# A change to a kernel

A Trainium2 kernel in raw Bass for eight cores. Each change is traced through the code before it is run; then its result is given, and at the end why.

## The inputs

The reference program's inputs, by name, type and shape, before any split over the cores:

~~~text
L0_attn_x: float32 [8, 2048, 1024]
L0_attn_ln_g: float32 [1024]
L0_attn_ln_b: float32 [1024]
L0_attn_Wx: float32 [1024, 1024]
L0_attn_Ww: float32 [1024, 1024]
L0_attn_bw: float32 [1024]
L0_attn_Wk: float32 [1024, 1024]
L0_attn_Wv: float32 [1024, 1024]
L0_attn_Wr: float32 [1024, 1024]
L0_attn_Wo: float32 [1024, 1024]
L0_ffn_ln_gamma: float32 [1024]
L0_ffn_ln_beta: float32 [1024]
L0_ffn_fc1_q: int32 [1024, 4096]
L0_ffn_fc1_scales: float32 [8, 4096]
L0_ffn_fc1_bias: float32 [4096]
L0_ffn_fc2_q: int32 [4096, 1024]
L0_ffn_fc2_scales: float32 [32, 1024]
L0_ffn_fc2_bias: float32 [1024]
~~~

## The kernel

This version passes the check below. Parts that the changes do not touch are left out, as marked.

~~~python
import itertools
import numpy as np
import ml_dtypes
from contextlib import ExitStack
import concourse.bass as bass
import concourse.mybir as mybir
from concourse.bass_utils import run_bass_kernel_spmd
F32 = mybir.dt.float32
F16 = mybir.dt.float16
BF16 = mybir.dt.bfloat16
I32 = mybir.dt.int32
AF = mybir.ActivationFunctionType
ALU = mybir.AluOpType
D = 1024
NH = 16
L = 128
W = 32
NSUB = 4
EPS = 1e-5
KSL = 8
T = 2048
NCH = T // L
KT_OFF = [0, 32, 96, 192]
KT_SZ = [32, 64, 96, 128]
R_C = 320
DEL_C = 448
EPS_C = 449
ES_C = 450
NE = 454
EST = 456
def build_constants():
    ind = np.triu(np.ones((L, L), np.float32))
    zero = np.zeros(L, np.float32)
    U = np.zeros((L, NE), np.float32)
    for i in range(NSUB):
        ref = ind[:, i * W - 1] if i else zero
        for s in range(KT_SZ[i]):
            U[:, KT_OFF[i] + s] = ind[:, s] - ref
        for t in range(i * W, (i + 1) * W):
            U[:, R_C + t] = ref - ind[:, t]
        U[:, ES_C + i] = -ref
    U[:, DEL_C] = -ind[:, 127]
    U[:, EPS_C] = ind[:, 95] - ind[:, 127]
    msk = (np.arange(L)[:, None] <= np.arange(L)[None, :]).astype(np.float32)
    return dict(c_U=U.astype(np.float16), c_MSK=msk.astype(ml_dtypes.bfloat16),
                c_ID=np.eye(128, dtype=np.float32).astype(ml_dtypes.bfloat16))
PRE = [("K", i) for i in range(8)] + [("Z", i) for i in range(4)] + [("R", i) for i in range(4)]
def slot_fill(s):
    p = s // 2 + 1
    blks = [("V", 2 * s), ("V", 2 * s + 1)]
    if s == 0:
        blks += [("R", 4 + j) for j in range(4)]
    if 0 < s and s + 1 < NCH:
        blks += [("Z", 2 * s + 2), ("Z", 2 * s + 3)]
    if 1 < s and p < NCH // 2:
        blks += [("K" if s % 2 == 0 else "R", 4 * p + j) for j in range(4)]
    return [blks[i:i + 1] for i in range(8)]
FILL = [slot_fill(s) for s in range(NCH)]
ORDER = list(PRE)
for _s in range(NCH):
    if _s:
        ORDER += [("O", 2 * _s - 2), ("O", 2 * _s - 1)]
    ORDER += [blk for pt in FILL[_s] for blk in pt]
ORDER += [("O", 2 * NCH - 2), ("O", 2 * NCH - 1)]
BLK_N = {blk: n for n, blk in enumerate(ORDER)}
NPB = 4
NDQ = 48
NQ2E = NDQ - 32
XT = [[s + 4] if s + 4 < NCH else [] for s in range(NCH)]
DQ_N = [0] + [3] * 11 + [4] * 3 + [3]
DQ = [list(range(sum(DQ_N[:s]), sum(DQ_N[:s + 1]))) for s in range(NCH)]
def build():
    nc = bass.Bass("TRN2", target_bir_lowering=False,
                   dynamic_dma_scratch_size=2048)
    ctx = ExitStack()
    def din(name, shape, dt=F32):
        return nc.dram_tensor(name, shape, dt, kind="ExternalInput").ap()
    x = din("x", [T, D])
    gc, bc = din("gc", [128, KSL]), din("bc", [128, KSL])
    g2c, b2c, b1c = din("g2c", [128, KSL]), din("b2c", [128, KSL]), din("b1c", [128, 32])
    bw = din("bw", [D])
    WxT, Ww = din("WxT", [D, D]), din("Ww", [D, D])
    Wk, Wv, Wr, Wo = (din(n, [D, D]) for n in ("Wk", "Wv", "Wr", "Wo"))
    q1, s1 = din("q1", [D, 4096], I32), din("s1", [8, 4096])
    q2, s2, b2f = din("q2", [4096, D], I32), din("s2", [32, D]), din("b2f", [D])
    c_U = din("c_U", [L, NE], F16)
    c_MSK, c_ID = din("c_MSK", [L, 128], BF16), din("c_ID", [128, 128], BF16)
    out = nc.dram_tensor("out", [T, D], F32, kind="ExternalOutput").ap()
    def dram(name, shape, dt):
        return nc.dram_tensor(name, shape, dt, kind="Internal").ap()
    u_d = dram("u_d", [T, D], F32)
    xn2_d = dram("xn2_d", [T, D], BF16)
    w1_d = dram("w1_d", [128, 32 * D], BF16)
    w2_d = dram("w2_d", [128, 32 * D], BF16)
    s1b_d = dram("s1b_d", [8, 4096], BF16)
    s2b_d = dram("s2b_d", [32, D], BF16)
    ARENA = (nc.sbuf_bytes_remaining - 64) & ~31
    arena = nc.alloc_sbuf_tensor("arena", [128, ARENA], mybir.dt.uint8)
    abase = nc.lookup_mloc(arena).addr
    at = [abase]
    def sb(name, shape, dt):
        o = at[0]
        at[0] = (o + int(np.prod(shape[1:])) * mybir.dt.size(dt) + 31) & ~31
        assert at[0] <= abase + ARENA, (name, at[0] - abase)
        return nc.alloc_sbuf_tensor_at(name, shape, dt, offset=o)
    gcol, bcol = sb("gcol", [128, KSL], F32), sb("bcol", [128, KSL], F32)
    g2col, b2col = sb("g2col", [128, KSL], F32), sb("b2col", [128, KSL], F32)
    b1col = sb("b1col", [128, 32], F32)
    m3c = sb("m3c", [128, 4 * NCH], F32)
    bn1, bn2, bn3 = (sb(f"bn{i}", [128, 12], F32) for i in (1, 2, 3))
    mv1 = [sb(f"mv1{i}", [128, 4], F32) for i in range(2)]
    rs1 = [sb(f"rs1{i}", [128, 2], F32) for i in range(2)]
    mv2 = [sb(f"mv2{i}", [128, 4], F32) for i in range(2)]
    mv3 = [sb(f"mv3{i}", [128, 4], F32) for i in range(2)]
    rs2 = [sb(f"rs2{i}", [128, 1], F32) for i in range(2)]
    nm3 = [sb(f"nm3{i}", [128, 1], F32) for i in range(2)]
    bnst = sb("bnst", [128, 2 * 12], F32)
    mv = sb("mv", [128, 2 * 2], F32)
    rs = sb("rs", [128, 2 * 4], F32)
    nhalf = sb("nhalf", [128, 2], F32)
    cU = sb("cU", [128, NE], F16)
    msk = sb("msk", [128, 128], BF16)
    idn = sb("idn", [128, 128], BF16)
    bwrow = sb("bwrow", [128, D + 128], BF16)
    ones = bwrow[0:1, D:D + 128]
    sc2 = sb("sc2", [128, D], BF16)
    wbase = at[0]
    wK, wR, wM, wV = (sb(n, [128, KSL * D], BF16) for n in ("wK", "wR", "wM", "wV"))
    hbase = at[0]
    vtm = [sb(f"vtm{i}", [128, D], BF16) for i in range(2)]
    ebase = at[0]
    Eb = [sb(f"Eb{i}", [128, KSL, EST], BF16) for i in range(2)]
    ktil = sb("ktil", [128, KSL, 320], BF16)
    rtil = sb("rtil", [128, KSL, 128], BF16)
    rt0 = sb("rt0", [128, KSL, 128], BF16)
    pev = [sb(f"pev{i}", [128, D], BF16) for i in range(2)]
    eend = at[0]
    xn_fm = [None] * 3
    xn_fm[1] = sb("xn_fm1", [128, KSL, 256], BF16)
    xbase = at[0]
    xn_fm[2] = sb("xn_fm2", [128, KSL, 256], BF16)
    xn_fm[0] = sb("xn_fm0", [128, KSL, 256], BF16)
    dbase = at[0]
    xb = [sb(f"xb{i}", [128, D], F32) for i in range(2)]
    zs = [sb(f"zs{i}", [128, 512], F32) for i in range(2)]
    rz = [sb(f"rz{i}", [128, 512], F32) for i in range(1)]
    xn_tm = sb("xn_tm", [128, D], BF16)
    kfm = [sb(f"kfm{i}", [128, KSL, 256], BF16) for i in range(2)]
    rfm = [sb(f"rfm{i}", [128, KSL, 256], BF16) for i in range(2)]
    spb = [sb(f"spb{i}", [128, D], F16) for i in range(2)]
    khtm = sb("khtm", [128, D], BF16)
    S = [sb(f"S{i}", [128, 512], BF16) for i in range(2)]
    Sd = sb("Sd", [128, 512], F32)
    Sa = sb("Sa", [128, 512], F32)
    yfm = [sb(f"yfm{i}", [128, D], BF16) for i in range(2)]
    dqw = [sb(f"dqw{i}", [128, D], BF16) for i in range(2)]
    wO = sb("wO", [128, KSL * D], BF16)
    dend = at[0]
    qbase = at[0]
    dqi = [sb(f"dqi{i}", [128, D], I32) for i in range(3)]
    obase = at[0]
    sc1 = sb("sc1", [128, 4 * D], BF16)
    rbase = at[0]
    xr = [sb(f"xr{i}", [128, D], F32) for i in range(3)]
    xn2b = sb("xn2b", [128, D], BF16)
    xn2f = [sb(f"xn2f{i}", [128, D], BF16) for i in range(2)]
    NRA, NRB = 6, 6
    at[0] = ebase
    wsa = [sb(f"wsa{i}", [128, D], F32) for i in range(NRA)]
    assert at[0] <= eend
    at[0] = qbase
    wsb = [sb(f"wsb{i}", [128, D], F32) for i in range(3)]
    at[0] = rbase
    wsb += [sb(f"wsb{i + 3}", [128, D], F32) for i in range(3)]
    xq = [nc.alloc_sbuf_tensor_at(f"xq{i}", [128, D], F32, offset=nc.lookup_mloc(rfm[i]).addr)
          for i in range(2)]
    at[0] = wbase
    fw1 = sb("fw1", [128, 32 * D], BF16)
    assert at[0] == hbase
    fh = sb("fh", [128, 32 * 512], BF16)
    assert at[0] <= xbase
    at[0] = xbase
# ... lines 183 to 198 left out
    up = nc.alloc_psum_tensor("up", [128, 1024], F32).ap()
    op = nc.alloc_psum_tensor("op", [128, 512], F32).ap()
    pb = [nc.alloc_psum_tensor(f"pb{i}", [128, 512], F32).ap() for i in range(NPB)]
    tb = nc.alloc_psum_tensor("tb", [128, 512], F32).ap()
# ... lines 203 to 205 left out
    def sem(name):
        return ctx.enter_context(nc.semaphore(name))
# ... lines 208 to 247 left out
    def x_home(c):
        if c in (2, 3):
            return xq[c - 2], 1, d_xq[c - 2]
        return xb[c % 2], (c // 2 if c >= 4 else 1), d_x[c % 2]
    def sync_prog(e):
        def x_load(c):
            dst, _, done = x_home(c)
            if c >= 4:
                e.wait_ge(s_xn, 1 + (c - 4) if c < 6 else c - 1)
            e.dma_start(out=dst[:, :], in_=x[L * c:L * (c + 1), :]).then_inc(done, 16)
        def wk_load(n):
            if n >= NRA:
                e.wait_ge(s_ck, n - NRA + 1)
            e.dma_start(out=wsa[n % NRA][:, :],
                        in_=Wk[128 * n:128 * (n + 1), :]).then_inc(d_wa[n % NRA], 16)
        def ww_load(n):
            h, j = n // 4, n % 4
            r = 8 + n
            if r - NRA < 8:
                e.wait_ge(s_ck, r - NRA + 1)
            else:
                e.wait_ge(s_cw, r - NRA - 7)
            e.dma_start(out=wsa[r % NRA][:, :].rearrange("q (a f) -> q a f", a=2),
                        in_=Ww[256 * j:256 * (j + 1), 512 * h:512 * (h + 1)].rearrange(
                            "(a q) f -> q a f", q=128)).then_inc(d_wa[r % NRA], 16)
        def wb_load(n):
            if n >= NRB:
                e.wait_ge(s_cp, n - NRB + 1)
            src = (WxT, Wr, Wv, Wo)[n // 8]
            e.dma_start(out=wsb[n % NRB][:, :],
                        in_=src[128 * (n % 8):128 * (n % 8 + 1), :]).then_inc(d_wb[n % NRB], 16)
# ... lines 279 to 348 left out
    def attn_stores(e, c):
        e.wait_ge(s_u, 2 * (c + 1))
        e.dma_start(out=u_d[L * c:L * (c + 1), :], in_=xr[c % 3][:, :]).then_inc(d_u[c % 3], 16)
        e.wait_ge(s_x2f, c + 1)
        e.dma_start(out=xn2_d[L * c:L * (c + 1), :],
                    in_=xn2f[c % 2][:, :]).then_inc(d_n[c % 2], 16)
    def dq_load(e, t):
        if t < 32:
            blk, j = t // 8, t % 8
            src = q1[128 * j:128 * (j + 1), 1024 * blk:1024 * (blk + 1)]
        else:
            src = q2[128 * (t - 32):128 * (t - 31), :]
        e.dma_start(out=dqi[t % 3][:, :], in_=src).then_inc(d_dqi[t % 3], 16)
    def dq_store(e, t):
        dst = w1_d if t < 32 else w2_d
        e.wait_ge(s_dq, t + 1)
        e.dma_start(out=dst[:, D * (t % 32):D * (t % 32 + 1)],
                    in_=dqw[t % 2][:, :]).then_inc(d_dqw[t % 2], 16)
        if t + 3 < NDQ:
            dq_load(e, t + 3)
    def fx_load(e, g):
        for j in range(4):
            c = 4 * g + j
            e.dma_start(out=fxn2[g % 2][:, :].rearrange("q (s t) -> q s t", s=KSL)
                        [:, :, 128 * j:128 * (j + 1)],
                        in_=xn2_d[L * c:L * (c + 1), :].rearrange(
                            "q (s t) -> q s t", s=KSL)).then_inc(d_fx[g % 2][j], 16)
    def w1_load(e, b):
        for t in range(2):
            e.wait_ge(d_dqw[t], 16 * 4 * (b + 1))
        e.dma_start(out=fw1[:, 8192 * b:8192 * (b + 1)],
                    in_=w1_d[:, 8192 * b:8192 * (b + 1)]).then_inc(d_w1[b], 16)
    def q2_load(e, m):
        e.dma_start(out=q2i[m % NQ2][:, :],
                    in_=q2[128 * (NQ2E + m):128 * (NQ2E + m + 1), :]).then_inc(d_q2[m % NQ2], 16)
    def u_load(e, c):
        e.dma_start(out=fu[c % 3][:, :],
                    in_=u_d[L * c:L * (c + 1), :]).then_inc(d_mi[c % 3], 16)
    def sync_ffn(e):
# ... lines 388 to 409 left out
        for b in range(3):
            e.wait_ge(d_u[b], 16 * (6 if b == 0 else 5))
        for b in range(2):
            e.wait_ge(d_n[b], 16 * 8)
# ... lines 414 to 431 left out
    def tensor_prog(e):
# ... lines 433 to 448 left out
        tensor_xT(e, 3)
        for blk in PRE[4:8]:
            tensor_block(e, blk)
        for k in range(KSL):
            e.wait_ge(s_cp, k + 1)
# ... lines 454 to 473 left out
        e.wait_ge(s_Mev, 16)
        for blk in PRE[8:]:
            tensor_block(e, blk)
        for s in range(NCH):
            tensor_slot(e, s)
        tensor_ffn(e)
    def tensor_xT(e, c):
        e.wait_ge(s_xn, c + 1)
        if 0 < c < 5:
            e.wait_ge(s_xnf, c)
        if c >= 5:
            e.wait_ge(s_S, c - 4)
        for k in range(KSL):
            ins = e.transpose(tbb[:, 128 * k:128 * (k + 1)], xn_tm[:, 128 * k:128 * (k + 1)],
                              idn[:, :])
        ins.then_inc(s_tx, 1)
    def tensor_block(e, blk):
        kd, idx = blk
        n = BLK_N[blk]
        bank = pb[n % NPB]
        if n >= NPB:
            pk, pi = ORDER[n - NPB]
            e.wait_ge(s_free[pk], pi + 1)
        if kd == "O":
            c, h = idx // 2, idx % 2
            e.wait_ge(s_y, 2 * c + 2)
            if idx == 0:
                e.wait_ge(s_cp, 26)
                e.wait_ge(s_co, 6)
            for k in range(KSL):
                ins = e.matmul(bank, yfm[c % 2][:, 128 * k:128 * (k + 1)],
                               wO[:, D * k + 512 * h:D * k + 512 * (h + 1)], start=(k == 0),
                               stop=(k == KSL - 1), skip_group_check=True)
        elif kd in "ZV":
            c, h = idx // 2, idx % 2
            w = wM if kd == "Z" else wV
            e.wait_ge(s_xnf, c + 1)
            if kd == "Z" and idx == 0:
                e.wait_ge(s_bw, 2)
            if kd == "V" and idx == 0:
                e.wait_ge(s_cp, 24)
            xs = xn_fm[(c // 2) % 3]
            t0 = 128 * (c % 2)
            for k in range(KSL):
                ins = e.matmul(bank, xs[:, k, t0:t0 + 128],
                               w[:, D * k + 512 * h:D * k + 512 * (h + 1)], start=(k == 0),
                               stop=(k == KSL - 1 and kd == "V"), skip_group_check=True)
            if kd == "Z":
                ins = e.matmul(bank, ones, bwrow[0:1, 512 * h:512 * (h + 1)], start=False,
                               stop=True, skip_group_check=True)
        else:
            p, m = idx // 4, idx % 4
            w = wK if kd == "K" else wR
            e.wait_ge(s_xnf, 2 * p + 2)
            if kd == "R" and idx == 0:
                e.wait_ge(s_cp, 16)
            for q in range(2):
                f0 = 128 * (2 * m + q)
                for k in range(KSL):
                    ins = e.matmul(bank[:, 256 * q:256 * (q + 1)], w[:, D * k + f0:D * k + f0 + 128],
                                   xn_fm[p % 3][:, k, :], start=(k == 0), stop=(k == KSL - 1),
                                   skip_group_check=True)
        ins.then_inc(s_mm[kd], 1)
    def tensor_E(e, c, sl):
        if sl < 2:
            if c:
                e.wait_ge(s_pe, 2 * c)
        else:
            e.wait_ge(s_E, 8 * c + sl - 1)
        e.wait_ge(s_sp, 2 * c + 1 + sl // 4)
        e.matmul(up[:, 512 * (sl % 2):512 * (sl % 2) + NE], spb[c % 2][:, 128 * sl:128 * (sl + 1)],
                 cU[:, :], start=True, stop=True, skip_group_check=True).then_inc(s_Emm, 1)
    def tensor_P(e, c, hh):
        e.wait_ge(s_kt, 8 * c + 4 * (hh + 1))
        e.wait_ge(s_rt, 2 * c + hh + 1)
        if hh:
            e.wait_ge(s_pe, 2 * c + 1)
        else:
            e.wait_ge(s_E, 8 * c + 8)
        for i in range(NSUB):
            sr = KT_SZ[i]
            for q in range(4):
                sl = 4 * hh + q
                for u in range(2):
                    ins = e.matmul(up[0:sr, 512 * u + 128 * q + 32 * i:512 * u + 128 * q + 32 * i + 32],
                                   ktil[64 * u:64 * u + 64, sl, KT_OFF[i]:KT_OFF[i] + sr],
                                   rtil[64 * u:64 * u + 64, sl, 32 * i:32 * i + 32],
                                   start=True, stop=True, skip_group_check=True)
        ins.then_inc(s_P, 1)
    def tensor_PV(e, c, hh):
        e.wait_ge(s_r0, 2 * c + hh + 1)
        if c or hh:
            e.wait_ge(s_y, 2 * c + hh)
        if c:
            e.wait_ge(s_S, c)
        e.wait_ge(s_v, 2 * c + 2)
        for q in range(4):
            sl = 4 * hh + q
            for u in range(2):
                e.matmul(op[64 * u:64 * u + 64, 128 * q:128 * (q + 1)],
                         S[c % 2][64 * u:64 * u + 64, 64 * sl:64 * (sl + 1)],
                         rt0[64 * u:64 * u + 64, sl, :], start=(q == 0), stop=False,
                         skip_group_check=True)
        e.wait_ge(s_pe, 2 * c + hh + 1)
        for q in range(4):
            sl = 4 * hh + q
            for u in range(2):
                h = 2 * sl + u
                ins = e.matmul(op[64 * u:64 * u + 64, 128 * q:128 * (q + 1)],
                               vtm[c % 2][:, 64 * h:64 * (h + 1)],
                               pev[hh][:, 512 * u + 128 * q:512 * u + 128 * (q + 1)],
                               start=False, stop=(q == 3), skip_group_check=True)
        ins.then_inc(s_PV, 1)
    def tensor_kT(e, c):
        if c:
            e.wait_ge(s_x2f, c)
        elif XT[c]:
            e.wait_ge(s_xnf, XT[c][0] + 1)
        for k in range(KSL):
            ins = e.transpose(tbb[:, 128 * k:128 * (k + 1)], ktil[:, k, 192:320], idn[:, :])
        ins.then_inc(s_tk, 1)
    def tensor_sadd(e, c):
        e.wait_ge(s_kh, c + 1)
        for h in range(NH):
            ins = e.matmul(tb[64 * (h % 2):64 * (h % 2) + 64, 64 * (h // 2):64 * (h // 2) + 64],
                           khtm[:, 64 * h:64 * (h + 1)], vtm[c % 2][:, 64 * h:64 * (h + 1)],
                           start=True, stop=True, skip_group_check=True)
        ins.then_inc(s_sa, 1)
    def tensor_x2T(e, c):
        e.wait_ge(s_x2, c + 1)
        if c == NCH - 1:
            e.wait_ge(s_x2f, c)
        elif XT[c + 1]:
            e.wait_ge(s_xnf, XT[c + 1][0] + 1)
        else:
            e.wait_ge(s_S, c + 1)
        for k in range(KSL):
            ins = e.transpose(tbb[:, 128 * k:128 * (k + 1)], xn2b[:, 128 * k:128 * (k + 1)],
                              idn[:, :])
        ins.then_inc(s_tx2, 1)
    def tensor_slot(e, s):
        def fill(i):
            for blk in FILL[s][i]:
                tensor_block(e, blk)
        tensor_E(e, s, 0)
        tensor_E(e, s, 1)
        if s:
            tensor_block(e, ("O", 2 * s - 2))
            tensor_block(e, ("O", 2 * s - 1))
        tensor_E(e, s, 2)
        tensor_E(e, s, 3)
        fill(0)
        tensor_E(e, s, 4)
        tensor_E(e, s, 5)
        fill(1)
        tensor_E(e, s, 6)
        tensor_E(e, s, 7)
        fill(2)
        for c in XT[s]:
            tensor_xT(e, c)
        fill(3)
        tensor_P(e, s, 0)
        fill(4)
        tensor_PV(e, s, 0)
        tensor_P(e, s, 1)
        if s:
            tensor_x2T(e, s - 1)
        fill(5)
        tensor_PV(e, s, 1)
        if s + 1 < NCH:
            tensor_kT(e, s)
        fill(6)
        if s + 1 < NCH:
            tensor_sadd(e, s)
        fill(7)
    def tensor_ffn(e):
        e.wait_ge(s_pe, 2 * NCH)
        for g in range(4):
            fx = fxn2[g % 2]
            for n in range(32):
                N = 32 * g + n
                if N == 2:
                    tensor_block(e, ("O", 2 * NCH - 2))
                    tensor_block(e, ("O", 2 * NCH - 1))
                    e.wait_ge(s_y, 2 * NCH)
                if N == 12:
                    tensor_x2T(e, NCH - 1)
                if N >= 3:
                    e.wait_ge(s_silu, N - 2)
                if g == 0 and n % 8 == 0:
                    e.wait_ge(d_w1[n // 8], 16)
                for k in range(KSL):
                    if n == 0:
                        e.wait_ge(s_fx, KSL * g + k + 1)
                    c0 = 8192 * (n // 8) + 1024 * k + 128 * (n % 8)
                    ins = e.matmul(f1b[N % 3], fw1[:, c0:c0 + 128],
                                   fx[:, 512 * k:512 * (k + 1)], start=(k == 0),
                                   stop=(k == KSL - 1), skip_group_check=True)
                ins.then_inc(s_f1, 1)
            if g == 0:
                e.wait_ge(s_v, 2 * NCH)
                e.wait_ge(s_u, 2 * NCH)
            for j in range(4):
                for hf in range(2):
                    i = 2 * (4 * g + j) + hf
                    if i >= 4:
                        e.wait_ge(s_t, i - 3)
                    for k in range(32):
                        if j == 0 and hf == 0:
                            e.wait_ge(s_silu, 32 * g + k + 1)
                        if i == 0 and k < NQ2E and k % 4 == 0:
                            e.wait_ge(d_w2[k // 4], 16)
                        if i == 0 and k >= NQ2E:
                            e.wait_ge(s_dq, NDQ + k - NQ2E + 1)
                        ins = e.matmul(pb[i % 4], fh[:, 512 * k + 128 * j:512 * k + 128 * (j + 1)],
                                       fw2[:, D * k + 512 * hf:D * k + 512 * (hf + 1)],
                                       start=(k == 0), stop=(k == 31), skip_group_check=True)
                    ins.then_inc(s_f2, 1)
    def vector_prog(e):
        e.memset(ones, 1.0).then_inc(s_init, 1)
        e.memset(nhalf[:, :], -0.5).then_inc(s_init, 1)
        e.memset(S[0][:, :], 0.0).then_inc(s_init, 1)
        vector_ln1(e, 0)
        for c in range(3):
            vector_ln1(e, c + 1)
            vector_xnf(e, c)
        vector_xnf(e, 3)
        e.wait_ge(d_bw, 32)
        for h in range(2):
            e.tensor_copy(out=bwrow[0:1, 512 * h:512 * (h + 1)],
                          in_=zs[h][0:1, :]).then_inc(s_bw, 1)
        for n in range(8):
            h, j = n // 4, n % 4
            r = 8 + n
            e.wait_ge(d_wa[r % NRA], 16 * (r // NRA + 1))
            e.tensor_copy(out=wV[:, 2 * D * j:2 * D * (j + 1)].rearrange("q (a f) -> q a f", a=2)
                          [:, :, 512 * h:512 * (h + 1)],
                          in_=wsa[r % NRA][:, :].rearrange("q (a f) -> q a f", a=2)).then_inc(s_cw, 1)
        vector_ln1(e, 4)
        for blk in PRE:
            vector_block(e, blk)
        for s in range(NCH):
            vector_slot(e, s)
        vector_ln2(e, NCH - 1)
        vector_u(e, NCH - 1)
        for m in range(4):
            vector_dequant2(e, m)
        vector_x2f(e, NCH - 1)
        for m in range(4, 32 - NQ2E):
            vector_dequant2(e, m)
        vector_ffn(e)
    def vector_ln1(e, c):
        m = mv1[c % 2]
        xt, n, landed = x_home(c)
        e.wait_ge(landed, 16 * n)
        for h in range(2):
            e.bn_stats(out=bn1[:, 6 * h:6 * h + 6],
                       in_=xt[:, 512 * h:512 * (h + 1)]).then_inc(s_b1, 1)
        e.wait_ge(s_b1, 3 * c + 2)
        if c >= 2:
            e.wait_ge(s_p1, 2 * (c - 1))
        e.bn_aggr(out=m[:, 0:2], in_=bn1[:, :]).then_inc(s_b1, 1)
        e.wait_ge(s_b1, 3 * c + 3)
        e.tensor_scalar(out=m[:, 2:3], in0=m[:, 1:2], scalar1=(1.0 + EPS), scalar2=EPS * EPS,
                        op0=ALU.mult, op1=ALU.add).then_inc(s_v1, 1)
    def vector_xnf(e, c):
        p = c // 2
        t0 = 128 * (c % 2)
        e.wait_ge(s_tx, c + 1)
# ... lines 743 to 750 left out
        ins.then_inc(s_xnf, 1)
    def vector_block(e, blk):
        kd, idx = blk
        bank = pb[BLK_N[blk] % NPB]
        c, h = idx // 2, idx % 2
        if kd == "Z":
            e.wait_ge(s_zl, idx + 1)
            if c >= 2:
                e.wait_ge(s_Emm, 8 * (c - 1))
            e.scalar_tensor_tensor(out=spb[c % 2][:, 512 * h:512 * (h + 1)], in0=bank, scalar=0.0,
                                   in1=zs[idx % 2][:, :], op0=ALU.max,
                                   op1=ALU.add).then_inc(s_sp, 1)
    def vector_kt(e, c, hh):
        p, t0 = c // 2, 128 * (c % 2)
        a, b = 4 * hh, 4 * hh + 4
        Ec = Eb[c % 2]
        e.wait_ge(s_E, 8 * c + b)
        e.wait_ge(s_k, 4 * p + 2 * (hh + 1))
        e.wait_ge(s_r, 4 * p + 2 * (hh + 1))
        if c:
            e.wait_ge(s_P, 2 * c - 1 + hh)
            if hh == 0:
                e.wait_ge(s_tk, c)
                e.wait_ge(s_r0, 2 * c)
        for i in range(NSUB):
            e.tensor_mul(out=ktil[:, a:b, KT_OFF[i]:KT_OFF[i] + KT_SZ[i]],
                         in0=kfm[p % 2][:, a:b, t0:t0 + KT_SZ[i]],
                         in1=Ec[:, a:b, KT_OFF[i]:KT_OFF[i] + KT_SZ[i]]).then_inc(s_kt, 1)
        e.tensor_mul(out=rtil[:, a:b, :], in0=rfm[p % 2][:, a:b, t0:t0 + 128],
                     in1=Ec[:, a:b, R_C:R_C + 128]).then_inc(s_rt, 1)
    def vector_pe(e, c, hh):
        e.wait_ge(s_P, 2 * c + hh + 1)
        if c:
            e.wait_ge(s_PV, 2 * c - 1 + hh)
        e.tensor_tensor(out=pev[hh][:, :].rearrange("q (n t) -> q n t", t=128),
                        in0=up.rearrange("q (n t) -> q n t", t=128),
                        in1=msk[:, :].unsqueeze(1).broadcast_to([128, 8, 128]),
                        op=ALU.mult).then_inc(s_pe, 1)
    def vector_state(e, c):
        e.wait_ge(s_sa, c + 1)
        e.tensor_tensor(out=Sa[:, :].rearrange("q (s n) -> q s n", n=64),
                        in0=tb.rearrange("q (s n) -> q s n", n=64),
                        in1=Eb[c % 2][:, :, EPS_C:EPS_C + 1].broadcast_to([128, KSL, 64]),
                        op=ALU.mult).then_inc(s_Sa, 1)
        e.wait_ge(s_Sa, c + 1)
        e.wait_ge(s_Sd, c + 1)
        if c:
            e.wait_ge(s_PV, 2 * c)
        e.tensor_add(out=S[(c + 1) % 2][:, :], in0=Sd[:, :], in1=Sa[:, :]).then_inc(s_S, 1)
    def vector_ln2(e, c):
        m = mv2[c % 2]
        for h in range(2):
            e.wait_ge(s_mm["O"], 2 * c + h + 1)
            e.bn_stats(out=bn2[:, 6 * h:6 * h + 6],
                       in_=pb[BLK_N[("O", 2 * c + h)] % NPB]).then_inc(s_b2, 1)
        e.wait_ge(s_b2, 3 * c + 2)
        if c >= 2:
            e.wait_ge(s_p2, 2 * (c - 1))
        e.bn_aggr(out=m[:, 0:2], in_=bn2[:, :]).then_inc(s_b2, 1)
        e.wait_ge(s_b2, 3 * c + 3)
        e.tensor_scalar_add(out=m[:, 2:3], in0=m[:, 1:2], scalar1=EPS).then_inc(s_v2, 1)
    def vector_u(e, c):
        xu = xr[c % 3]
        e.wait_ge(s_p2, 2 * c + 1)
        e.wait_ge(d_xr[c % 3], 16 * (c // 3 + 1))
        for h in range(2):
            e.scalar_tensor_tensor(out=xu[:, 512 * h:512 * (h + 1)],
                                   in0=pb[BLK_N[("O", 2 * c + h)] % NPB], scalar=rs2[c % 2][:, 0:1],
                                   in1=xu[:, 512 * h:512 * (h + 1)], op0=ALU.mult,
                                   op1=ALU.add).then_inc(s_u, 1)
            e.wait_ge(s_u, 2 * c + h + 1)
            e.bn_stats(out=bn3[:, 6 * h:6 * h + 6],
                       in_=xu[:, 512 * h:512 * (h + 1)]).then_inc(s_b3, 1)
        m = mv3[c % 2]
        e.wait_ge(s_b3, 3 * c + 2)
        if c >= 2:
            e.wait_ge(s_p3, 3 * (c - 1))
        e.bn_aggr(out=m[:, 0:2], in_=bn3[:, :]).then_inc(s_b3, 1)
        e.wait_ge(s_b3, 3 * c + 3)
        e.tensor_scalar_add(out=m[:, 2:3], in0=m[:, 1:2], scalar1=EPS).then_inc(s_v3, 1)
        e.tensor_scalar(out=m[:, 3:4], in0=m[:, 1:2], scalar1=(1.0 + EPS), scalar2=EPS * EPS,
                        op0=ALU.mult, op1=ALU.add).then_inc(s_v3, 1)
    def vector_x2f(e, c):
        e.wait_ge(s_tx2, c + 1)
        if c >= 2:
            e.wait_ge(d_n[c % 2], 16 * (c // 2))
        e.tensor_copy(out=xn2f[c % 2][:, :], in_=tbb[:, :]).then_inc(s_x2f, 1)
    def vector_dequant(e, t):
        b = t % 2
        if t == 0:
            e.wait_ge(d_sc, 32)
        e.wait_ge(d_dqi[t % 3], 16 * (t // 3 + 1))
        if t >= 2:
            e.wait_ge(d_dqw[b], 16 * (t // 2))
        scl = sc1[:, D * (t // 8):D * (t // 8 + 1)] if t < 32 else sc2[:, :]
        e.scalar_tensor_tensor(out=dqw[b][:, :], in0=dqi[t % 3][:, :], scalar=-128.0, op0=ALU.add,
                               in1=scl, op1=ALU.mult).then_inc(s_dq, 1)
    def vector_dequant2(e, m):
        k = NQ2E + m
        e.wait_ge(d_q2[m % NQ2], 16 * (m // NQ2 + 1))
        if m == 0:
            e.wait_ge(s_mm["O"], 2 * NCH)
            for b in range(2):
                e.wait_ge(d_dqw[b], 16 * NDQ // 2)
        e.scalar_tensor_tensor(out=fw2[:, D * k:D * (k + 1)], in0=q2i[m % NQ2][:, :],
                               scalar=-128.0, op0=ALU.add, in1=sc2[:, :],
                               op1=ALU.mult).then_inc(s_dq, 1)
    def vector_slot(e, s):
        dq = iter(DQ[s])
        def fill(i):
            for blk in FILL[s][i]:
                vector_block(e, blk)
        def dequant(n=1):
            for t in itertools.islice(dq, n):
                vector_dequant(e, t)
        def wo_cast(a, b):
            for k in range(a, b):
                r = 24 + k
                e.wait_ge(d_wb[r % NRB], 16 * (r // NRB + 1))
                e.tensor_copy(out=wO[:, D * k:D * (k + 1)], in_=wsb[r % NRB][:, :]).then_inc(s_co, 1)
        if 0 < s and s + 4 < NCH:
            vector_ln1(e, s + 4)
        if s:
            vector_ln2(e, s - 1)
        vector_kt(e, s, 0)
        if s:
            vector_u(e, s - 1)
        vector_kt(e, s, 1)
        dequant()
        if s == 0:
            e.wait_ge(s_Mmm, 16)
            wo_cast(2, 5)
        fill(2)
        for c in XT[s]:
            vector_xnf(e, c)
        vector_pe(e, s, 0)
        fill(3)
        if s:
            vector_x2f(e, s - 1)
        vector_pe(e, s, 1)
        if s == 0:
            wo_cast(5, 8)
        dequant(3)
        if s + 1 < NCH:
            vector_state(e, s)
        if s == 15:
            vector_fx(e, 0)
    def vector_fx(e, g):
        for j in range(4):
            e.wait_ge(d_fx[g % 2][j], 16 * (g // 2 + 1))
        for k in range(KSL):
            sl = fxn2[g % 2][:, 512 * k:512 * (k + 1)]
            e.tensor_scalar(out=sl, in0=sl, scalar1=g2col[:, k:k + 1], scalar2=b2col[:, k:k + 1],
                            op0=ALU.mult, op1=ALU.add).then_inc(s_fx, 1)
    def vector_ffn(e):
        e.wait_ge(d_b2, 16)
        e.tensor_scalar_mul(out=b2h[:, :], in0=b2h[:, :], scalar1=0.5).then_inc(s_b2h, 1)
        for c in range(NCH):
            b, q = c % 2, c % 3
            e.wait_ge(s_xp, 2 * (c + 1))
            for hf in range(2):
                i = 2 * c + hf
                tl = ft[b][:, 512 * hf:512 * (hf + 1)]
                e.wait_ge(s_f2, i + 1)
                e.scalar_tensor_tensor(out=tl, in0=pb[i % 4], scalar=0.5, op0=ALU.mult,
                                       in1=tl, op1=ALU.add).then_inc(s_t, 1)
                e.wait_ge(s_t, i + 1)
                if c >= 2 and hf == 0:
                    e.wait_ge(s_mv, c - 1)
                e.bn_stats(out=bnst[:, 12 * b + 6 * hf:12 * b + 6 * hf + 6],
                           in_=tl).then_inc(s_bn, 1)
            e.wait_ge(s_bn, 2 * (c + 1))
            if c >= 2:
                e.wait_ge(s_rs, 4 * (c - 1))
            e.bn_aggr(out=mv[:, 2 * b:2 * b + 2],
                      in_=bnst[:, 12 * b:12 * (b + 1)]).then_inc(s_mv, 1)
            if c % 4 == 0 and c // 4 + 1 < 4:
                vector_fx(e, c // 4 + 1)
            e.wait_ge(s_id, c + 1)
            e.wait_ge(d_mi[q], 16 * (c // 3 + 1))
            e.tensor_add(out=fo[b][:, :], in0=fo[b][:, :], in1=fu[q][:, :]).then_inc(s_out, 1)
    def scalar_prog(e):
        for n in range(8):
            e.wait_ge(d_wa[n % NRA], 16 * (n // NRA + 1))
            e.activation(out=wK[:, D * n:D * (n + 1)], in_=wsa[n % NRA][:, :],
                         func=AF.Identity).then_inc(s_ck, 1)
        for blk in PRE[:8]:
            scalar_block(e, blk)
        for m in range(16):
            i, h = m % 8, m // 8
            e.wait_ge(s_Mmm, m + 1)
            e.activation(out=wM[:, D * i + 512 * h:D * i + 512 * (h + 1)], in_=mbanks[m % 8],
                         func=AF.Identity).then_inc(s_Mev, 1)
        for blk in PRE[8:]:
            scalar_block(e, blk)
        for s in range(NCH):
            scalar_slot(e, s)
        scalar_ffn(e)
    def scalar_block(e, blk):
        kd, idx = blk
        bank = pb[BLK_N[blk] % NPB]
        if kd == "Z":
            z = zs[idx % 2]
            e.wait_ge(s_mm["Z"], idx + 1)
            if idx >= 2:
                e.wait_ge(s_sp, idx - 1)
            e.activation(out=z[:, :], in_=bank, func=AF.Abs).then_inc(s_za, 1)
            e.wait_ge(s_za, idx + 1)
            e.activation(out=z[:, :], in_=z[:, :], func=AF.Exp, scale=-1.0).then_inc(s_ze, 1)
            e.wait_ge(s_ze, idx + 1)
            e.activation(out=z[:, :], in_=z[:, :], func=AF.Ln, bias=1.0).then_inc(s_zl, 1)
        elif kd == "K":
            p, m = idx // 4, idx % 4
            e.wait_ge(s_mm["K"], idx + 1)
            if p >= 2:
                e.wait_ge(s_kt, 8 * 2 * (p - 1))
            e.activation(out=kfm[p % 2][:, 2 * m:2 * m + 2, :].rearrange("q s t -> q (s t)"),
                         in_=bank, func=AF.Identity).then_inc(s_k, 1)
        elif kd == "V":
            c, h = idx // 2, idx % 2
            e.wait_ge(s_mm["V"], idx + 1)
            if c >= 2:
                e.wait_ge(s_sa, c - 1)
            e.activation(out=vtm[c % 2][:, 512 * h:512 * (h + 1)], in_=bank,
                         func=AF.Identity).then_inc(s_v, 1)
        elif kd == "R":
            p, m = idx // 4, idx % 4
            e.wait_ge(s_mm["R"], idx + 1)
            if idx:
                e.wait_ge(s_r, idx)
            e.activation(out=rz[0][:, :], in_=bank, func=AF.Exp, scale=-1.0).then_inc(s_re, 1)
            e.wait_ge(s_re, idx + 1)
            e.activation(out=rz[0][:, :], in_=rz[0][:, :], func=AF.Ln, bias=1.0).then_inc(s_rl, 1)
            e.wait_ge(s_rl, idx + 1)
            if p >= 2:
                e.wait_ge(s_rt, 2 * 2 * (p - 1))
            e.activation(out=rfm[p % 2][:, 2 * m:2 * m + 2, :].rearrange("q s t -> q (s t)"),
                         in_=rz[0][:, :], func=AF.Exp, scale=-1.0).then_inc(s_r, 1)
    def scalar_E(e, c, sl):
        e.wait_ge(s_Emm, 8 * c + sl + 1)
        if c >= 2 and sl == 0:
            e.wait_ge(s_S, c - 1)
            e.wait_ge(s_kt, 8 * (c - 1))
            e.wait_ge(s_rt, 2 * (c - 1))
            e.wait_ge(s_r0, 2 * (c - 1))
        e.activation(out=Eb[c % 2][:, sl, 0:NE],
                     in_=up[:, 512 * (sl % 2):512 * (sl % 2) + NE], func=AF.Exp).then_inc(s_E, 1)
    def scalar_y(e, c, hh):
        e.wait_ge(s_PV, 2 * c + hh + 1)
        if c >= 2:
            e.wait_ge(s_mm["O"], 2 * (c - 1))
        e.activation(out=yfm[c % 2][:, 512 * hh:512 * (hh + 1)], in_=op,
                     func=AF.Identity).then_inc(s_y, 1)
    def scalar_x2(e, c):
        e.wait_ge(s_p3, 3 * (c + 1))
        e.wait_ge(s_u, 2 * (c + 1))
        if c:
            e.wait_ge(s_tx2, c)
        e.activation(out=xn2b[:, :].rearrange("q (j k r) -> q k j r", j=8, k=8),
                     in_=xr[c % 3][:, :].rearrange("q (k j r) -> q k j r", j=8, k=8),
                     func=AF.Identity, scale=m3c[:, 4 * c + 1:4 * c + 2], bias=nm3[c % 2][:, 0:1]).then_inc(s_x2, 1)
    def scalar_slot(e, s):
        def fill(i):
            for blk in FILL[s][i]:
                scalar_block(e, blk)
        for sl in range(4):
            scalar_E(e, s, sl)
        fill(0)
        scalar_E(e, s, 4)
        scalar_E(e, s, 5)
        fill(1)
        scalar_E(e, s, 6)
        scalar_E(e, s, 7)
        fill(2)
        if s:
            scalar_x2(e, s - 1)
        fill(3)
        fill(4)
        scalar_y(e, s, 0)
        fill(5)
        scalar_y(e, s, 1)
        if s + 1 < NCH:
            e.wait_ge(s_tk, s + 1)
            e.activation(out=khtm[:, :], in_=tbb[:, :], func=AF.Identity).then_inc(s_kh, 1)
        fill(6)
        fill(7)
    def scalar_ffn(e):
        for g in range(4):
            for n in range(32):
                e.wait_ge(s_f1, 32 * g + n + 1)
                if n == 0 and g:
                    e.wait_ge(s_f2, 8 * g)
                if n == 0 and g == 0:
                    e.wait_ge(s_PV, 2 * NCH)
                    e.wait_ge(s_r0, 2 * NCH)
                if n == 9 and g == 0:
                    scalar_x2(e, NCH - 1)
                e.activation(out=fh[:, 512 * n:512 * (n + 1)],
                             in_=f1b[(32 * g + n) % 3], func=AF.Silu,
                             bias=b1col[:, n:n + 1]).then_inc(s_silu, 1)
                if n == 4 and g:
                    scalar_out(e, 4 * g - 1)
            for j in range(3):
                scalar_out(e, 4 * g + j)
        scalar_out(e, NCH - 1)
    def scalar_out(e, c):
        b = c % 2
        e.wait_ge(s_rs, 4 * (c + 1))
        if c >= 2:
            e.wait_ge(d_o[b], 16 * (c // 2))
        e.activation(out=fo[b][:, :], in_=ft[b][:, :], func=AF.Identity,
                     scale=rs[:, 4 * b + 1:4 * b + 2],
                     bias=rs[:, 4 * b + 3:4 * b + 4]).then_inc(s_id, 1)
    def gpsimd_prog(e):
        e.dma_start(out=s1b_d, in_=s1).then_inc(d_scl, 16)
        e.dma_start(out=s2b_d, in_=s2).then_inc(d_scl, 16)
        e.wait_ge(s_init, 3)
        for c in range(4):
            gpsimd_xn(e, c)
        for n in range(26):
            dst = (wO, wR, wV, wO)[n // 8]
            k = n % 8
            if n == 16:
                e.wait_ge(s_Mmm, 16)
                gpsimd_xn(e, 4)
            e.wait_ge(d_wb[n % NRB], 16 * (n // NRB + 1))
            e.tensor_copy(out=dst[:, D * k:D * (k + 1)],
                          in_=wsb[n % NRB][:, :]).then_inc(s_cp, 1)
        for s in range(NCH):
            if 0 < s and s + 4 < NCH:
                gpsimd_xn(e, s + 4)
            if s:
                gpsimd_ln2(e, s - 1)
            gpsimd_r0(e, s, 0)
            if s:
                gpsimd_ln3(e, s - 1)
            gpsimd_r0(e, s, 1)
            if s + 1 < NCH:
                e.wait_ge(s_S, s)
                if s:
                    e.wait_ge(s_E, 8 * s + 8)
                e.tensor_tensor(out=Sd[:, :].rearrange("q (s n) -> q s n", n=64),
                                in0=S[s % 2][:, :].rearrange("q (s n) -> q s n", n=64),
                                in1=Eb[s % 2][:, :, DEL_C:DEL_C + 1].broadcast_to([128, KSL, 64]),
                                op=ALU.mult).then_inc(s_Sd, 1)
        gpsimd_ln2(e, NCH - 1)
        gpsimd_ln3(e, NCH - 1)
        gpsimd_ffn(e)
    def gpsimd_xn(e, c):
        m, r = mv1[c % 2], rs1[c % 2]
        e.wait_ge(s_v1, c + 1)
        e.tensor_tensor(out=r[:, 0:1], in0=m[:, 2:3], in1=nhalf[:, 0:1],
                        op=ALU.pow).then_inc(s_p1, 1)
        e.wait_ge(s_p1, 2 * c + 1)
        e.tensor_scalar(out=r[:, 1:2], in0=m[:, 0:1], scalar1=r[:, 0:1], scalar2=-1.0,
                        op0=ALU.mult, op1=ALU.mult).then_inc(s_p1, 1)
        e.wait_ge(s_p1, 2 * c + 2)
        if c:
            e.wait_ge(s_tx, c)
        e.tensor_scalar(out=xn_tm[:, :], in0=x_home(c)[0][:, :], scalar1=r[:, 0:1],
                        scalar2=r[:, 1:2], op0=ALU.mult, op1=ALU.add).then_inc(s_xn, 1)
    def gpsimd_r0(e, c, hh):
        a, b = 4 * hh, 4 * hh + 4
        e.wait_ge(s_rt, 2 * c + hh + 1)
        if c:
            e.wait_ge(s_PV, 2 * c - 1 + hh)
        e.tensor_tensor(out=rt0[:, a:b, :].rearrange("q s (i t) -> q s i t", t=32),
                        in0=rtil[:, a:b, :].rearrange("q s (i t) -> q s i t", t=32),
                        in1=Eb[c % 2][:, a:b, ES_C:ES_C + 4].unsqueeze(3).broadcast_to(
                            [128, 4, 4, 32]), op=ALU.mult).then_inc(s_r0, 1)
    def gpsimd_ln2(e, c):
        m = mv2[c % 2]
        e.wait_ge(s_v2, c + 1)
        if c >= 2:
            e.wait_ge(s_u, 2 * (c - 1))
        e.tensor_tensor(out=rs2[c % 2][:, :], in0=m[:, 2:3], in1=nhalf[:, 0:1],
                        op=ALU.pow).then_inc(s_p2, 1)
        e.wait_ge(s_p2, 2 * c + 1)
        e.tensor_scalar(out=m3c[:, 4 * c + 3:4 * c + 4], in0=m[:, 0:1], scalar1=rs2[c % 2][:, 0:1],
                        scalar2=-1.0, op0=ALU.mult, op1=ALU.mult).then_inc(s_p2, 1)
    def gpsimd_ln3(e, c):
        m = mv3[c % 2]
        e.wait_ge(s_v3, 2 * c + 2)
        e.tensor_tensor(out=m3c[:, 4 * c:4 * c + 2], in0=m[:, 2:4], in1=nhalf[:, 0:2],
                        op=ALU.pow).then_inc(s_p3, 1)
        e.wait_ge(s_p3, 3 * c + 1)
# ... lines 1137 to 1166 left out
    def gpsimd_pre(e, c):
        b, q = c % 2, c % 3
        e.wait_ge(d_mi[q], 16 * (c // 3 + 1))
        if c >= 2:
            e.wait_ge(s_id, c - 1)
        e.tensor_scalar(out=ft[b][:, :], in0=fu[q][:, :],
                        scalar1=m3c[:, 4 * c:4 * c + 1], scalar2=m3c[:, 4 * c + 2:4 * c + 3],
                        op0=ALU.mult, op1=ALU.add).then_inc(s_xp, 1)
        e.wait_ge(s_xp, 2 * c + 1)
        e.tensor_add(out=ft[b][:, :], in0=ft[b][:, :], in1=b2h[:, :]).then_inc(s_xp, 1)
# ... lines 1177 to 1183 left out
def by_group(v):
    v = np.reshape(v, (8, 8, 16)).transpose(1, 0, 2)
    return np.ascontiguousarray(np.reshape(v, (KSL, 128)).T)
def hidden(a):
    lead = np.shape(a)[:-1]
    a = np.reshape(a, lead + (32, 32, 4))
    return np.ascontiguousarray(np.swapaxes(a, -3, -2)).reshape(lead + (4096,))
# ... lines 1191 to 1219 left out
~~~

## The check

Each version is built for the chip and then run in the instruction-level simulator with its race detector on. The run must end, and the outputs must be finite and agree with the reference within bounds. A version can fail by a data race, a semaphore race, a deadlock, NaN or inf, wrong values, a read of memory that it has not written, or a refusal by the build. The simulator fills memory that was never written with NaN and refuses most reads of bytes that still belong to an earlier tile.

## Change 1, to the kernel above

~~~diff
--- before.py
+++ after.py
@@ -44,22 +44,23 @@
     msk = (np.arange(L)[:, None] <= np.arange(L)[None, :]).astype(np.float32)
     return dict(c_U=U.astype(np.float16), c_MSK=msk.astype(ml_dtypes.bfloat16),
                 c_ID=np.eye(128, dtype=np.float32).astype(ml_dtypes.bfloat16))
-PRE = [("K", i) for i in range(8)] + [("Z", i) for i in range(4)] + [("R", i) for i in range(4)]
+PRE = [("K", i) for i in range(8)] + [("Z", i) for i in range(2)] + [("R", i) for i in range(4)]
 def slot_fill(s):
     p = s // 2 + 1
-    blks = [("V", 2 * s), ("V", 2 * s + 1)]
     if s == 0:
-        blks += [("R", 4 + j) for j in range(4)]
+        blks = [("Z", 2), ("Z", 3), ("V", 0), ("V", 1), ("R", 6), ("R", 7)]
+    else:
+        blks = [("V", 2 * s), ("V", 2 * s + 1)]
     if 0 < s and s + 1 < NCH:
         blks += [("Z", 2 * s + 2), ("Z", 2 * s + 3)]
     if 1 < s and p < NCH // 2:
         blks += [("K" if s % 2 == 0 else "R", 4 * p + j) for j in range(4)]
     return [blks[i:i + 1] for i in range(8)]
 FILL = [slot_fill(s) for s in range(NCH)]
+LEAD = [[("O", 2 * s - 2), ("O", 2 * s - 1)] if s else [("R", 4), ("R", 5)] for s in range(NCH)]
 ORDER = list(PRE)
 for _s in range(NCH):
-    if _s:
-        ORDER += [("O", 2 * _s - 2), ("O", 2 * _s - 1)]
+    ORDER += LEAD[_s]
     ORDER += [blk for pt in FILL[_s] for blk in pt]
 ORDER += [("O", 2 * NCH - 2), ("O", 2 * NCH - 1)]
 BLK_N = {blk: n for n, blk in enumerate(ORDER)}
@@ -617,9 +618,8 @@
                 tensor_block(e, blk)
         tensor_E(e, s, 0)
         tensor_E(e, s, 1)
-        if s:
-            tensor_block(e, ("O", 2 * s - 2))
-            tensor_block(e, ("O", 2 * s - 1))
+        for blk in LEAD[s]:
+            tensor_block(e, blk)
         tensor_E(e, s, 2)
         tensor_E(e, s, 3)
         fill(0)
@@ -1013,7 +1013,11 @@
         def fill(i):
             for blk in FILL[s][i]:
                 scalar_block(e, blk)
-        for sl in range(4):
+        for sl in range(2):
+            scalar_E(e, s, sl)
+        for blk in LEAD[s]:
+            scalar_block(e, blk)
+        for sl in range(2, 4):
             scalar_E(e, s, sl)
         fill(0)
         scalar_E(e, s, 4)
~~~

### Trace

1. The diff, in order.
   - `PRE`: Z drops from four blocks to two (Z0, Z1). K0-7 and R0-3 stay.
   - `slot_fill(0)`: the list becomes Z2, Z3, V0, V1, R6, R7, so fill points 0 to 5 change owner. The other slots keep V, V, Z, Z, ...
   - `LEAD`: a new table, [R4, R5] for slot 0 and the two O blocks for the rest. `ORDER` and so `BLK_N` are rebuilt from it, which touches the `pb` banks and the `s_free` waits.
   - `tensor_slot`: the two O calls become a loop over `LEAD[s]`, after E0 and E1.
   - `scalar_slot`: E0, E1, then the `LEAD[s]` blocks, then E2, E3. This touches `rz[0]`, `rfm[1]`, `s_re`, `s_rl`, `s_r`.
   - No hunk touches the Vector queue's code.

2. Block numbering. New order: K0-7 = 0-7, Z0 = 8, Z1 = 9, R0-R3 = 10-13, R4 = 14, R5 = 15, Z2 = 16, Z3 = 17, V0 = 18, V1 = 19, R6 = 20, R7 = 21, then O0 = 22 and O1 = 23. Before, PRE had 16 blocks and slot 0 had six, so O0 was also 22. From slot 1 on, the banks are unchanged. The tensor issue order in slot 0 is E0, E1, R4, R5, E2, E3, Z2, E4, E5, Z3, E6, E7, V0, xT(4), V1, P0, R6, PV0, P1, R7, PV1. This agrees with `ORDER`, so the numbering itself is sound.

3. `LEAD` for s > 0 on the scalar queue. `scalar_block` has branches for Z, K, V and R only. An O block computes `bank` and falls through with no instruction. In the last slot, `LEAD[15]` is O28, O29, which also emits nothing. Nothing is added there.

4. Can R4 and R5 run in the lead position? Tensor R4 waits `s_xnf` >= 2*1+2 = 4. `vector_xnf(e, 3)` is issued before the Vector queue's PRE blocks, so this is met. Bank 14 % 4 = 2 was last used by R0 (n = 10); the free wait is on the R entry with value 1, and scalar runs R0 in `PRE[8:]`. Scalar R4 waits `s_mm["R"]` >= 5 and `s_r` >= 4, the latter from R3. The scalar queue reaches it after E0 and E1, which need `s_sp` >= 1, given by Z0. No cycle.

5. Does the earlier R4 overwrite data still needed in `rfm[1]`? `xq[1]` shares that address and holds x chunk 3. Its readers are `vector_ln1(e, 3)` and `gpsimd_xn(e, 3)`. R4's matmul waits `s_xnf` >= 4, which follows `s_tx` of chunk 3, which follows `s_xn` = 4, signalled by the gpsimd read. The bn_stats read precedes that through `s_v1`. Closed by `e.wait_ge(s_xnf, 2 * p + 2)`.

6. Z2 and Z3 on tensor and scalar. Tensor Z2 (n = 16, bank 0) waits for R2 (n = 12), and Z3 (n = 17, bank 1) waits for R3. Both have been evacuated in scalar's PRE part. `s_xnf` >= 2 holds. Scalar Z2 is at fill 0: it waits `s_mm["Z"]` >= 3 and `s_sp` >= 1 before rewriting `zs[0]`. Scalar Z3 waits `s_sp` >= 2 before `zs[1]`. Vector's PRE loop handles Z0 and Z1, which gives exactly `s_sp` = 2. Both scalar chains complete and raise `s_zl` to 4.

7. Who runs the Vector half of Z2 and Z3? The half is
   `e.scalar_tensor_tensor(out=spb[c % 2]..., in0=bank, ...).then_inc(s_sp, 1)`, issued from `vector_block`. `vector_block` is called from `for blk in PRE` and from `fill` inside `vector_slot`. That function calls only `fill(2)` and `fill(3)`.
   For a middle slot, s = 5: `FILL` = [V10], [V11], [Z12], [Z13], ... and points 2 and 3 are the Z blocks, so both are served.
   For s = 0 after the change: point 0 = Z2, point 1 = Z3, point 2 = V0, point 3 = V1. `fill(2)` gets V0 and `fill(3)` gets V1, and `vector_block` emits nothing for kind V. Points 0 and 1 are never visited. Z2 and Z3 are no longer in `PRE` either. The softplus writes to `spb[1]` for chunk 1 are therefore not issued by any queue, and `s_sp` stays at 2 through slot 0.

8. First consumer on the tensor queue. R6 is n = 20, and `n - NPB` = 16 is Z2, so `tensor_block` executes `e.wait_ge(s_free["Z"], 3)`. The definition of `s_free` is in a left-out part. If it maps Z to `s_sp`, the count that follows the last reader of the bank, the wait wants 3 and finds 2; tensor stops at fill(4) of slot 0, after P0. That mapping is not printed, so the argument should not depend on it.

9. The consumer that is printed: `tensor_E(e, 1, 0)` opens slot 1 on the tensor queue and waits `s_sp` >= 2*1 + 1 + 0 = 3. Could the Vector queue supply the third increment later? Its next Z calls are Z4 and Z5 at fill points 2 and 3 of slot 1. Before them, Vector slot 1 runs `vector_ln1(e, 5)` and then `vector_ln2(e, 0)`, which waits `s_mm["O"]` >= 1. Block O0 is issued by tensor in `LEAD[1]`, after E(1,0) and E(1,1). Tensor thus waits on `s_sp` from Vector, while Vector waits on O0 from tensor. Neither queue can pass its wait, since each sequencer handles its stream in order. Even if `s_free["Z"]` is something else, the cycle stands.

10. With the stop at R6, does Vector escape? It passes `vector_pe(e, 0, 0)` (P0 is before R6), then waits in `vector_pe(e, 0, 1)` for `s_P` >= 2. P1 comes after R6 and PV0 on tensor. Vector stays there, and scalar waits in R6 for `s_mm["R"]` >= 7. This is also a standstill.

11. Is some other fault met earlier? E(0,4) to E(0,7) need `s_sp` >= 2, met by Z0 and Z1. `vector_kt` for chunk 0 needs `s_k` and `s_r` up to 4, given by K0-3 and R0-3. V0 (n = 18) and V1 (n = 19) wait for R4 and R5, which scalar runs before E2. `spb[1]` is not read, because E(1,0) sits behind the unmet wait, so the unwritten bytes do not surface. Bank 0 of Z2 is not rewritten by R6 if the free wait holds. No unordered access appears before the stop on the printed lines.

12. Weighing. The renumbering, the R4/R5 lead and the scalar halves of Z2 and Z3 all hold. The Vector halves of Z2 and Z3 are lost because the blocks moved to points 0 and 1 while `vector_slot` visits only 2 and 3. `s_sp` stops at 2, and tensor waits for 3 by E(1,0) at the latest, on every schedule. The forecast is a hang.

Verdict before the run: it deadlocks (chance of passing: 2 in 100).

### Result

The version deadlocked.

~~~text
DeadlockException: Deadlock detected!
simulate(): machine quiescent with 5 timeline(s) still parked — deadlock:
  Core 0: DVE waits for PE, PE waits for DVE.
  Core 0: DVE is stuck at I-8375 (EventSemaphore, just before kernel.py:785): s_P (Sem153) is 1 and must be >= 2. PE I-1316 (Matmult, kernel.py:559) would add 1, but comes 71 instructions after I-1245, where PE is stuck; 30 more instructions would add to it.
  Core 0: PE is stuck at I-1245 (EventSemaphore, just before kernel.py:534): s_sp (Sem142) is 2 and must be >= 3. DVE I-8442 (TensorScalarPtr, kernel.py:760) would add 1, but comes 67 instructions after I-8375, where DVE is stuck; 27 more instructions would add to it.
  Core 0: SP is stuck at I-261 (EventSemaphore, just before kernel.py:325): s_co (Sem121) is 3 and must be >= 6. DVE I-8378 (TensorCopy, kernel.py:870) would add 1, but comes 3 instructions after I-8375, where DVE is stuck; 2 more instructions would add to it.
  Core 0: PL is stuck at I-11634 (EventSemaphore, just before kernel.py:1106): s_v1 (Sem129) is 5 and must be >= 6. DVE I-8395 (TensorScalarPtr, kernel.py:737) would add 1, but comes 20 instructions after I-8375, where DVE is stuck; 10 more instructions would add to it.
  Core 0: ACT is stuck at I-10186 (EventSemaphore, just before kernel.py:981): s_mmR (Sem136) is 6 and must be >= 7. PE I-1262 (Matmult, kernel.py:534) would add 1, but comes 17 instructions after I-1245, where PE is stuck; 25 more instructions would add to it.
~~~

## Trying a fix

Step 7 found this fault; step 8 gives the stop at line 534. PE's s_sp is 2 and must be >= 3; DVE's s_P is 1 and must be >= 2. `vector_slot` has to serve fill points 0 and 1, in block order, before it waits for P1.

~~~diff
--- before.py
+++ after.py
@@ -881,4 +881,6 @@
             e.wait_ge(s_Mmm, 16)
             wo_cast(2, 5)
+        fill(0)
+        fill(1)
         fill(2)
         for c in XT[s]:
~~~

Z2 and Z3 now raise `s_sp` to 3 and 4 before either `vector_pe` wait, which frees R6, R7 and E(1,0). Their `s_zl` inputs need only scalar and tensor work placed before R6, so no new cycle shows. Later slots have V blocks at points 0 and 1, which emit nothing on Vector. No buffer is added. The remaining risk is a left-out wait that counts on the old position of Z2 and Z3 or of the R blocks. Chance of passing: 91 in 100.

The patched version passed the check.

The run confirms that Vector calls for Z2 and Z3 in slot 0 cure the fault; it was not run on a chip. The two calls also put each block's own `s_zl` wait back on the Vector queue. Both stand behind `wo_cast(2, 5)`, so R6 also waits for those casts; between the two `vector_pe` calls would likely do too. "Need only scalar and tensor work" is false: ACT's Z2 and Z3 also wait for `s_sp` 1 and 2, from Vector's Z0 and Z1.

## Why change 1 failed

The rule is that a count reaches a wait only if some queue issues the increment, and issues it before any wait of its own that needs work which the waiting queue has only after the stopped wait. It comes from the code and the message. In the kernel before the change, `for blk in PRE` on the Vector queue ran Z2 and Z3 ahead of slot 0.

A chip would hang too, by the same rule. The Trainium skill (Debugging Trainium Hangs) names an unsatisfiable set of waits as a cause.

The trace in hindsight. Step 7 decided it, and step 8 gave the place of the stop.

One false step. Step 1 says "fill points 0 to 5 change owner"; only points 0 to 3 do. The old list V0, V1, R4, R5, R6, R7 already had R6 and R7 at points 4 and 5.

Step 8 left open whether `s_free` maps Z to `s_sp`, a left-out line; the message settles that it does. Step 10's picture is the one reached. The cycle of step 9, at E(1,0), is real in the code but PE never gets there. The trace named no second fault, and the patched version showed none.

To carry over. When blocks move between lists that several engine queues walk, check for each queue that its loop visits the new position of every block it has work for, and that no increment has come to stand behind a wait that needs work from beyond the first wait that counts it.
